# A change to a kernel

A Trainium2 kernel in raw Bass. Each change is traced through the code before it is run; then its result is given, and at the end why.

## The inputs

From the reference program:

~~~python
kernel_name = 'mk_decoder_postln_d1_seqx_r8_eb86b8'
~~~

The reference program's inputs, by name, type and shape:

~~~text
x: float32 [8, 128, 512]
ctx_4096: float32 [8, 128, 512]
mask_1x1xSxS2_ff0: float32 [1, 1, 128, 128]
L0_attn_w_in: float32 [1284, 512]
L0_attn_conv_w: float32 [768, 4]
L0_attn_conv_b: float32 [768]
L0_attn_A_log: float32 [4]
L0_attn_D: float32 [4]
L0_attn_dt_bias: float32 [4]
L0_attn_w_out: float32 [512, 512]
L0_attn_ln1_w: float32 [512]
L0_attn_ln2_w: float32 [512]
L0_attn_gate_w: float32 [1792, 512]
L0_attn_up_w: float32 [1792, 512]
L0_attn_down_w: float32 [512, 1792]
L0_xattn_Wq: float32 [4096, 512]
L0_xattn_Wk: float32 [1024, 512]
L0_xattn_Wv: float32 [1024, 512]
L0_xattn_Wo: float32 [512, 4096]
L0_xattn_q_norm_w: float32 [128]
L0_xattn_k_norm_w: float32 [128]
L0_ffn_router_w: float32 [4, 512]
L0_ffn_A: float32 [4, 16, 512]
L0_ffn_B: float32 [4, 512, 16]
~~~

## The kernel

This version passes the check below. Parts that the changes do not touch are left out, as marked.

~~~python
from contextlib import ExitStack
import concourse.bass as bass
from concourse import mybir
B, L, DM = 8, 128, 512
P = 128
KT = DM // P
HALF = 4
NTOK = HALF * L
NH, DSTATE, DCONV = 4, 128, 4
NCONV = 6
NPIECE = NCONV + NH
INTER = 1792
MLP_IT = INTER // (2 * P)
GROUPS, GH, HD = 8, 4, 128
NE, RANK = 4, 16
EPS = 1e-5
LORA_SCALE = 4.0
ATANH_TERMS = 8
def build_program(nc, x, ctx_t, mask, consts, chan, rows, w_dt, w_in, w_out, w_gu, w_dn,
                  w_q, w_kv, w_o, w_ra, w_b, out):
    fp32 = mybir.dt.float32
    f32r = mybir.dt.float32r
    bf16 = mybir.dt.bfloat16
    ALU = mybir.AluOpType
    ACT = mybir.ActivationFunctionType
    X = mybir.AxisListType.X
    ctx = ExitStack()
    with ctx:
        def sb(where, name, shape, dt=fp32):
            return where.enter_context(nc.sbuf_tensor(name, shape, dt))
        def sem(name):
            return ctx.enter_context(nc.semaphore(name))
        def f32(ap):
            return ap.bitcast(fp32)
        act_hi = sb(ctx, "act_hi", [P, KT, B * L], f32r)
        act_lo = sb(ctx, "act_lo", [P, KT, B * L], f32r)
        res = sb(ctx, "res", [P, B, DM])
# ... lines 38 to 42 left out
        ident, tri_half, strict = cst[:, 0:P], cst[:, P:2 * P], cst[:, 2 * P:3 * P]
# ... lines 44 to 57 left out
            wdt_hi = sb(m, "wdt_hi", [P, KT * NH], f32r)
            wdt_lo = sb(m, "wdt_lo", [P, KT * NH], f32r)
# ... lines 60 to 67 left out
            xbc = sb(m, "xbc", [P, 2, NCONV, NTOK])
            dt_row = sb(m, "dt_row", [NH, NTOK])
            diag_d = sb(m, "diag_d", [P, NH, L])
            zt = sb(m, "zt", [P, NH, B * L])
            xtok = sb(m, "xtok", [P, 2, P])
            md = sb(m, "md", [P, 2, NH, L])
            em = sb(m, "em", [P, 2, NH, L])
            att = sb(m, "att", [P, NH, L])
            yb = sb(m, "yb", [P, 2, NH, L])
            y_hi = sb(m, "y_hi", [P, 4, NH, L], f32r)
            y_lo = sb(m, "y_lo", [P, 4, NH, L], f32r)
# ... lines 79 to 118 left out
        bank = [ctx.enter_context(nc.psum_tensor(f"bank{i}", [P, 512], fp32)) for i in range(8)]
# ... lines 120 to 133 left out
        n_t, n_hi, n_lo, n_bn, n_mv = sem("n_t"), sem("n_hi"), sem("n_lo"), sem("n_bn"), sem("n_mv")
# ... lines 135 to 149 left out
        dt_mm, dt_ev, dt_t = sem("dt_mm"), sem("dt_ev"), sem("dt_t")
        dt_a, dt_exp_done, dt_done, diag_done = sem("dt_a"), sem("dt_exp_done"), sem("dt_done"), sem("diag_done")
        md_done, xt_mm, xt_ev, cum_mm, exp_done = (sem("md_done"), sem("xt_mm"), sem("xt_ev"),
                                                   sem("cum_mm"), sem("exp_done"))
        em_done, sc_mm, att_done, y_mm, y1_done = (sem("em_done"), sem("sc_mm"), sem("att_done"),
                                                   sem("y_mm"), sem("y1_done"))
        yhi_done, ylo_done = sem("yhi_done"), sem("ylo_done")
        o_mm, o_add = sem("o_mm"), sem("o_add")
# ... lines 158 to 174 left out
        OUT_COL = 0
        DN_COL, GU_COL = 2048, 3072
        WKV_COL = 0
        WQ_COL = [1024, 1536, 3072, 3584]
        WQ_SLOT = [1, 3, 4, 5]
        WO_COL = [2048, 2560, 4096, 4608]
        RAC = NE + NE * RANK
        def mamba_raw(p):
            return raw_b[:, (p - 4) * 512:(p - 3) * 512] if 4 <= p < 8 else raw_a[:, p % 8 * 512:(p % 8 + 1) * 512]
        @block.sync
        def _(sp_eng):
            def load_x(b):
                sp_eng.dma_start(res[:, b, :], x[b]).then_inc(ld_x[b], 16)
            def load_win(p):
                if p >= 8:
                    sp_eng.wait_ge(win_l, p - 7)
                sp_eng.dma_start(mamba_raw(p), w_in[p]).then_inc(ld_win[p % 8], 16)
# ... lines 192 to 221 left out
            def load_xre(b):
                if b >= 2:
                    sp_eng.wait_ge(x_add, b - 1)
                sp_eng.dma_start(xre[:, b % 2, :], x[b]).then_inc(ld_xre[b % 2], 16)
# ... lines 226 to 272 left out
        def _(pe):
            mm = nc.tensor.matmul
            def mm3(o, l_hi, l_lo, r_hi, r_lo, first, last):
                mm(o, l_hi, r_hi, start=first, stop=False)
                mm(o, l_hi, r_lo, start=False, stop=False)
                return mm(o, l_lo, r_hi, start=False, stop=last)
            def norm_t(i, banks):
                pe.wait_ge(n_x, i + 1)
                if i >= 2:
                    pe.wait_ge(n_lo, i - 1)
                for k in range(KT):
                    t = nc.tensor.transpose(banks[i % 2][:, k * P:(k + 1) * P],
                                            xn[:, i % 2, k * P:(k + 1) * P], ident)
                t.then_inc(n_t, 1)
            order = [(n, p) for n in range(2) for p in range(NPIECE)]
            def in_step(f):
                n, p = order[f]
                pe.wait_ge(win_l, p + 1)
                pe.wait_ge(n_lo, 4 * n + 4)
                if f >= 2:
                    pn, pp = order[f - 2]
                    if pp < NCONV:
                        pe.wait_ge(conv_ev, NCONV * pn + pp + 1)
                    else:
                        pe.wait_ge(z_out, NH * pn + pp - NCONV + 1)
                for k in range(KT):
                    c0 = p * 512 + k * P
                    tok = slice(n * NTOK, (n + 1) * NTOK)
                    t = mm3(bank[f % 2][:, :], w_hi[:, c0:c0 + P], w_lo[:, c0:c0 + P],
                            act_hi[:, k, tok], act_lo[:, k, tok], k == 0, k == KT - 1)
                t.then_inc(in_mm, 1)
            def dt_step(n):
                pe.wait_ge(dt_w, 2)
                if n:
                    pe.wait_ge(dt_a, 1)
                for k in range(KT):
                    t = mm3(bank[7][0:NH, :], wdt_hi[:, k * NH:(k + 1) * NH], wdt_lo[:, k * NH:(k + 1) * NH],
                            act_hi[:, k, n * NTOK:(n + 1) * NTOK], act_lo[:, k, n * NTOK:(n + 1) * NTOK],
                            k == 0, k == KT - 1)
                t.then_inc(dt_mm, 1)
            def dt_turn(n):
                pe.wait_ge(dt_ev, n + 1)
                for j in range(HALF):
                    t = nc.tensor.transpose(bank[7][:, j * NH:(j + 1) * NH], dt_row[:, j * L:(j + 1) * L],
                                            ident[0:NH, 0:NH])
                t.then_inc(dt_t, 1)
            def ssm1(b):
                n, tok = b // HALF, slice(b % HALF * L, (b % HALF + 1) * L)
                pe.wait_ge(conv_out, NCONV * n + NCONV)
                if b:
                    pe.wait_ge(xt_ev, b)
                nc.tensor.transpose(bank[5][:, 0:P], xbc[:, n, 0, tok], ident).then_inc(xt_mm, 1)
                pe.wait_ge(md_done, b + 1)
                if b:
                    pe.wait_ge(exp_done, b)
                mm(bank[2][:, :], strict, md[:, b % 2, :, :], start=True, stop=True).then_inc(cum_mm, 1)
                if b:
                    pe.wait_ge(att_done, b)
                mm(bank[3][:, :], xbc[:, n, 1, tok], xbc[:, n, 2:6, tok], start=True, stop=True).then_inc(sc_mm, 1)
            def ssm2(b):
                pe.wait_ge(att_done, b + 1)
                pe.wait_ge(xt_ev, b + 1)
                if b:
                    pe.wait_ge(y1_done, b)
                mm(bank[4][:, :], xtok[:, b % 2, :], att[:, :, :], start=True, stop=True).then_inc(y_mm, 1)
            def out_step(b):
                pe.wait_ge(wout_l, 4)
                pe.wait_ge(ylo_done, b + 1)
                if b >= 2:
                    pe.wait_ge(o_add, b - 1)
                for k in range(NH):
                    c0 = OUT_COL + k * 512
                    t = mm3(bank[6 + b % 2][:, :], y_hi[:, b % 4, k, :], y_lo[:, b % 4, k, :],
                            w_hi[:, c0:c0 + 512], w_lo[:, c0:c0 + 512], k == 0, k == NH - 1)
                t.then_inc(o_mm, 1)
            pe.wait_ge(ld_small[0], 16)
# ... lines 349 to 356 left out
                in_step(f)
            for i in range(4, 8):
                norm_t(i, (bank[2], bank[3]))
            for f in range(6, 10):
                in_step(f)
            dt_step(1)
            in_step(10)
            dt_turn(1)
            in_step(11)
            pe.wait_ge(n_lo, 8)
            ssm1(0)
            in_step(12)
            ssm2(0)
            ssm1(1)
            in_step(13)
            ssm2(1)
            ssm1(2)
            in_step(14)
            ssm2(2)
            ssm1(3)
            in_step(15)
            ssm2(3)
            in_step(16)
            pe.wait_ge(dt_a, 2)
            in_step(17)
            out_step(0)
            ssm1(4)
            out_step(1)
            in_step(18)
            ssm2(4)
            ssm1(5)
            out_step(2)
            in_step(19)
            ssm2(5)
            ssm1(6)
            out_step(3)
            pe.wait_ge(z_out, 8)
            norm_t(8, tb)
            ssm2(6)
            ssm1(7)
            norm_t(9, tb)
            out_step(4)
            norm_t(10, tb)
            ssm2(7)
            out_step(5)
            norm_t(11, tb)
            out_step(6)
            norm_t(12, tb)
            out_step(7)
            pe.wait_ge(y1_done, 8)
            def gu_step(c, k, n):
                m_i = 2 * n + k
                pe.wait_ge(gu_l, 4 * c + 2 * k + 2)
                if not (isinstance(c, int) and 4 * c + m_i < 2):
                    pe.wait_ge(h_done, 4 * c + m_i - 1)
                tok = slice(n * NTOK, (n + 1) * NTOK)
                for which in range(2):
                    o = bank[(2, 4)[m_i % 2] + which]
                    for kk in range(KT):
                        c0 = GU_COL + (2 * k + which) * 512 + kk * P
                        t = mm3(o[:, :], w_hi[:, c0:c0 + P], w_lo[:, c0:c0 + P],
                                act_hi[:, kk, tok], act_lo[:, kk, tok], kk == 0, kk == KT - 1)
                t.then_inc(gu_mm, 1)
            def dn_step(c, b):
                pe.wait_ge(hlo_done, 4 * c + 2 * (b // HALF) + 2)
                if b == 0:
                    pe.wait_ge(dn_l, 2 * c + 2)
                pe.wait_ge(o_add, 8 + 8 * c + b - 1)
                tok = slice(b * L, (b + 1) * L)
                for k in range(2):
                    c0 = DN_COL + k * 512
# ... lines 428 to 649 left out
        def _(act):
            A = nc.scalar.activation
            def square(i):
                if i < 8:
                    act.wait_ge(ld_x[i], 16)
                else:
                    act.wait_ge(o_add, i - 7)
                if i >= 1:
                    act.wait_ge(n_ssq, i)
                A(junk[:, :], res[:, i % 8, :], ACT.Square, accum_out=stat[:, i:i + 1]).then_inc(n_ssq, 1)
            def norm_hi(i, banks):
                act.wait_ge(n_t, i + 1)
                b = i % 8
                A(act_hi[:, :, b * L:(b + 1) * L], banks[i % 2][:, :].rearrange("p (k n) -> p k n", k=KT),
                  ACT.Copy).then_inc(n_hi, 1)
            def win_hi(p):
                act.wait_ge(ld_win[p % 8], 16 * (p // 8 + 1))
                A(w_hi[:, p * 512:(p + 1) * 512], mamba_raw(p), ACT.Copy).then_inc(win_h, 1)
            nb = (bank[2], bank[3])
            square(0)
            square(1)
            win_hi(0)
            norm_hi(0, nb)
            act.wait_ge(ld_small[3], 16)
            A(wdt_hi[:, :], wdt_raw[:, :], ACT.Copy).then_inc(dt_w, 1)
            square(2)
            norm_hi(1, nb)
            square(3)
            norm_hi(2, nb)
            win_hi(1)
            act.wait_ge(ld_small[1], 16)
            A(a2[:, :], row_sb[:, 2 * DM:2 * DM + NH], ACT.Exp).then_inc(setup_a, 1)
            norm_hi(3, nb)
            win_hi(2)
            win_hi(3)
            order = [(n, p) for n in range(2) for p in range(NPIECE)]
            def in_evac(f):
                n, p = order[f]
                act.wait_ge(in_mm, f + 1)
                if p < NCONV:
                    q = NCONV * n + p
                    if q == 0:
                        act.wait_ge(setup_v, 4)
                    if q >= 2:
                        act.wait_ge(conv_c, q - 1)
                    A(pre[:, q % 2, :, DCONV - 1:], bank[f % 2][:, :].rearrange("p (s n) -> p s n", s=HALF),
                      ACT.Copy)
                    if q >= 3:
                        act.wait_ge(conv_out, q - 2)
                    A(cbuf[:, q % 3, :], bank[f % 2][:, :], ACT.Identity,
                      bias=cw[:, NCONV * DCONV + p:NCONV * DCONV + p + 1],
                      scale=cw[:, p * DCONV + DCONV - 1:p * DCONV + DCONV]).then_inc(conv_ev, 1)
                else:
                    i = NH * n + p - NCONV
                    if i >= 1:
                        act.wait_ge(z_out, i)
                    A(th[:, 0, :], bank[f % 2][:, :], ACT.Tanh, scale=0.5).then_inc(z_th, 1)
            def conv_tanh(q):
                act.wait_ge(conv_c, q + 1)
                if q >= 2:
                    act.wait_ge(conv_out, q - 1)
                A(th[:, 1 + q % 2, :], cbuf[:, q % 3, :], ACT.Tanh).then_inc(conv_th, 1)
            def dt_evac(n):
                act.wait_ge(dt_mm, n + 1)
                if n:
                    act.wait_ge(dt_t, n)
                A(dt_row[:, :], bank[7][0:NH, :], ACT.Copy).then_inc(dt_ev, 1)
            def dt_exp(n):
                act.wait_ge(dt_a, n + 1)
                A(sp[:, 2, :], sp[:, 1, :], ACT.Exp).then_inc(dt_exp_done, 1)
            def x_evac(b):
                act.wait_ge(xt_mm, b + 1)
                if b >= 2:
                    act.wait_ge(y_mm, b - 1)
                A(xtok[:, b % 2, :], bank[5][:, 0:P], ACT.Copy).then_inc(xt_ev, 1)
            def decay(b):
                act.wait_ge(cum_mm, b + 1)
                if b == 0:
                    act.wait_ge(setup_v, 4)
                if b >= 2:
                    act.wait_ge(att_done, b - 1)
                for h in range(NH):
                    t = A(em[:, b % 2, h, :], bank[2][:, h * L:(h + 1) * L], ACT.Exp, scale=a2[:, h:h + 1])
                t.then_inc(exp_done, 1)
            def y_split(b):
                act.wait_ge(y1_done, b + 1)
                if b >= 4:
                    act.wait_ge(o_mm, b - 3)
                A(y_hi[:, b % 4, :, :], yb[:, b % 2, :, :], ACT.Copy).then_inc(yhi_done, 1)
# ... lines 739 to 757 left out
            square(7)
            in_evac(5)
            conv_tanh(4)
            for i in range(4, 8):
                norm_hi(i, nb)
            win_hi(9)
            in_evac(6)
            conv_tanh(5)
            for f in range(7, 10):
                in_evac(f)
            dt_evac(1)
            in_evac(10)
            dt_exp(1)
            in_evac(11)
            conv_tanh(6)
            x_evac(0)
            decay(0)
            in_evac(12)
            conv_tanh(7)
            x_evac(1)
            decay(1)
            in_evac(13)
            conv_tanh(8)
            y_split(0)
            x_evac(2)
            decay(2)
            in_evac(14)
            conv_tanh(9)
            y_split(1)
            x_evac(3)
            decay(3)
            def wout_hi(k):
                if k == 0:
                    act.wait_ge(ld_wout, 16)
                    act.wait_ge(in_mm, 14)
                A(w_hi[:, OUT_COL + k * 512:OUT_COL + (k + 1) * 512], raw_b[:, k * 512:(k + 1) * 512],
                  ACT.Copy).then_inc(wout_h, 1)
            for k in range(2):
                wout_hi(k)
            in_evac(15)
            conv_tanh(10)
            for k in range(2, 4):
                wout_hi(k)
            y_split(2)
            in_evac(16)
            conv_tanh(11)
            y_split(3)
            in_evac(17)
            x_evac(4)
            decay(4)
            square(8)
            in_evac(18)
            x_evac(5)
            decay(5)
            in_evac(19)
            y_split(4)
            square(9)
            square(10)
            y_split(5)
            tb = (bank[0], bank[1])
            def gu_hi(c, i):
                act.wait_ge(ld_gu, 16 * c + 16)
                if isinstance(c, int) and c == 0:
                    act.wait_ge(in_mm, 20)
                else:
                    act.wait_ge(gu_mm, 4 * c)
                A(w_hi[:, GU_COL + i * 512:GU_COL + (i + 1) * 512], raw_a[:, i * 512:(i + 1) * 512],
                  ACT.Copy).then_inc(gu_h, 1)
            def dn_hi(c, i):
                act.wait_ge(ld_dn, 16 * c + 16)
                if not (isinstance(c, int) and c == 0):
                    act.wait_ge(o_mm, 8 + 8 * c)
                A(w_hi[:, DN_COL + i * 512:DN_COL + (i + 1) * 512], raw_b[:, i * 512:(i + 1) * 512],
                  ACT.Copy).then_inc(dn_h, 1)
            x_evac(6)
            decay(6)
            gu_hi(0, 0)
            square(11)
            norm_hi(8, tb)
            gu_hi(0, 1)
            y_split(6)
            x_evac(7)
            decay(7)
            norm_hi(9, tb)
            gu_hi(0, 2)
            square(12)
            norm_hi(10, tb)
            y_split(7)
            gu_hi(0, 3)
            square(13)
            norm_hi(11, tb)
            square(14)
            norm_hi(12, tb)
            square(15)
            def silu(c, m_i):
                act.wait_ge(gu_mm, 4 * c + m_i + 1)
                if not (isinstance(c, int) and 4 * c + m_i < 2):
                    act.wait_ge(h_done, 4 * c + m_i - 1)
                A(sg[:, m_i % 2, :], bank[(2, 4)[m_i % 2]][:, :], ACT.Silu).then_inc(silu_done, 1)
# ... lines 857 to 992 left out
            def res_copy(i):
                act.wait_ge(n_x, i + 1)
                A(res[:, i - 16, :], xn[:, i % 2, :], ACT.Copy).then_inc(res_x, 1)
# ... lines 996 to 1021 left out
            def gate_exp(i):
                act.wait_ge(lg_done, i + 1)
                A(ge[:, 4 * i:4 * i + 4, :], ge[:, 4 * i:4 * i + 4, :], ACT.Exp).then_inc(f_exp, 1)
            def mt_evac(i):
                act.wait_ge(mt_mm, i + 1)
                A(midt[:, 4 * i:4 * i + 4, :], bank[(2, 7)[i]][0:NE * RANK, :].rearrange("p (b n) -> p b n", b=4),
                  ACT.Copy).then_inc(mt_ev, 1)
# ... lines 1029 to 1048 left out
        def _(pool):
            TT = nc.gpsimd.tensor_tensor
            def lo(dst, src, hi, done):
                TT(dst, src, f32(hi), ALU.subtract).then_inc(done, 1)
            def rsqrt(i):
                pool.wait_ge(n_var, i + 1)
                TT(rstd[:, i:i + 1], var[:, i:i + 1], pow_m[:, 0:1], ALU.pow).then_inc(n_rstd, 1)
            def win_rest(p):
                pool.wait_ge(win_h, p + 1)
                s = slice(p * 512, (p + 1) * 512)
                lo(w_lo[:, s], mamba_raw(p), w_hi[:, s], win_l)
# ... lines 1060 to 1073 left out
            def decay_in(b):
                pool.wait_ge(dt_done, b // HALF + 1)
                if b >= 2:
                    pool.wait_ge(em_done, b - 1)
                    pool.wait_ge(cum_mm, b - 1)
                TT(md[:, b % 2, :, :], dt_sb[:, b * NH:(b + 1) * NH].unsqueeze(2).to_broadcast([P, NH, L]),
                   tri_half.unsqueeze(1).to_broadcast([P, NH, L]), ALU.mult).then_inc(md_done, 1)
            def decay_out(b):
                pool.wait_ge(exp_done, b + 1)
                TT(em[:, b % 2, :, :], em[:, b % 2, :, :], md[:, b % 2, :, :], ALU.mult).then_inc(em_done, 1)
            def y_rest(b):
                pool.wait_ge(yhi_done, b + 1)
                lo(y_lo[:, b % 4, :, :], yb[:, b % 2, :, :], y_hi[:, b % 4, :, :], ylo_done)
# ... lines 1087 to 1091 left out
            def wout_rest(k):
                pool.wait_ge(wout_h, k + 1)
                s = slice(OUT_COL + k * 512, OUT_COL + (k + 1) * 512)
                lo(w_lo[:, s], raw_b[:, k * 512:(k + 1) * 512], w_hi[:, s], wout_l)
            for b in range(4):
                decay_out(b)
                decay_in(b + 2)
                if b:
                    y_rest(b - 1)
            wout_rest(0)
            wout_rest(1)
            y_rest(3)
            wout_rest(2)
            wout_rest(3)
            def gu_rest(c, i):
                pool.wait_ge(gu_h, 4 * c + i + 1)
                s = slice(GU_COL + i * 512, GU_COL + (i + 1) * 512)
                lo(w_lo[:, s], raw_a[:, i * 512:(i + 1) * 512], w_hi[:, s], gu_l)
            def dn_rest(c, i):
                pool.wait_ge(dn_h, 2 * c + i + 1)
                s = slice(DN_COL + i * 512, DN_COL + (i + 1) * 512)
                lo(w_lo[:, s], raw_b[:, i * 512:(i + 1) * 512], w_hi[:, s], dn_l)
            decay_out(4)
            decay_in(6)
            rsqrt(8)
            y_rest(4)
            decay_out(5)
            decay_in(7)
            rsqrt(9)
            rsqrt(10)
            y_rest(5)
            decay_out(6)
            gu_rest(0, 0)
            rsqrt(11)
            y_rest(6)
            decay_out(7)
            gu_rest(0, 1)
            rsqrt(12)
            gu_rest(0, 2)
            y_rest(7)
            gu_rest(0, 3)
            for i in range(13, 16):
                rsqrt(i)
            def add_x(b):
                pool.wait_ge(ld_xre[b % 2], 16 * (b // 2 + 1))
                pool.wait_ge(n_x, 9 + b)
                TT(res[:, b, :], res[:, b, :], xre[:, b % 2, :], ALU.add).then_inc(x_add, 1)
            def mlp_step(c):
                first, last = (isinstance(c, int) and c == x for x in (0, MLP_IT - 1))
# ... lines 1141 to 1159 left out
            def wkv_rest(g, i):
                pool.wait_ge(wkv_h, 2 * g + i + 1)
                s = slice(WKV_COL + i * 512, WKV_COL + (i + 1) * 512)
                lo(w_lo[:, s], raw_b[:, i * 512:(i + 1) * 512], w_hi[:, s], wkv_l)
            def wq_rest(g, h):
                pool.wait_ge(wq_h, 4 * g + h + 1)
                s = slice(WQ_COL[h], WQ_COL[h] + 512)
                lo(w_lo[:, s], raw_a[:, h * 512:(h + 1) * 512], w_hi[:, s], wq_l)
            def wo_rest(g, h):
                pool.wait_ge(wo_h, 4 * g + h + 1)
                s = slice(WO_COL[h], WO_COL[h] + 512)
                lo(w_lo[:, s], raw_b[:, h * 512:(h + 1) * 512], w_hi[:, s], wo_l)
# ... lines 1172 to 1186 left out
            def p_scale(g, jj):
                pool.wait_ge(p_rec, 8 * g + jj + 1)
                TT(pb[:, jj % 2, :, :], pb[:, jj % 2, :, :],
                   prec[:, jj % 2, :].unsqueeze(2).to_broadcast([P, GH, L]), ALU.mult).then_inc(p_norm, 1)
# ... lines 1191 to 1228 left out
        def _(dve):
            V = nc.vector
            TT, STT, TS = V.tensor_tensor, V.scalar_tensor_tensor, V.tensor_scalar
            count = [0]
            def link(ins):
                count[0] += 1
                ins.then_inc(vch, 1)
                dve.wait_ge(vch, count[0])
            def lo(dst, src, hi, done):
                TT(dst, src, f32(hi), ALU.subtract).then_inc(done, 1)
            def rms_var(i):
                dve.wait_ge(n_ssq, i + 1)
                TS(var[:, i:i + 1], stat[:, i:i + 1], 1.0 / DM, EPS, ALU.mult, ALU.add).then_inc(n_var, 1)
            def rms_x(i):
                dve.wait_ge(n_rstd, i + 1)
                if i == 0:
                    dve.wait_ge(ld_small[1], 16)
                if i >= 2:
                    dve.wait_ge(n_t, i - 1)
                STT(xn[:, i % 2, :], res[:, i % 8, :], rstd[:, i:i + 1],
                    row_sb[:, i // 8 * DM:(i // 8 + 1) * DM], ALU.mult, ALU.mult).then_inc(n_x, 1)
            def norm_lo(i, banks):
                dve.wait_ge(n_hi, i + 1)
                b = i % 8
                lo(act_lo[:, :, b * L:(b + 1) * L], banks[i % 2][:, :].rearrange("p (k n) -> p k n", k=KT),
                   act_hi[:, :, b * L:(b + 1) * L], n_lo)
# ... lines 1255 to 1259 left out
            rms_var(1)
            rms_x(0)
            rms_x(1)
            norm_lo(0, nb)
            rms_var(2)
            rms_x(2)
            norm_lo(1, nb)
            dve.wait_ge(dt_w, 1)
            TT(wdt_lo[:, :], wdt_raw[:, :], f32(wdt_hi[:, :]), ALU.subtract).then_inc(dt_w, 1)
            rms_var(3)
            rms_x(3)
            norm_lo(2, nb)
            dve.wait_ge(ld_small[2], 16)
            TS(cw[:, :], chan_sb[:, 0:NCONV * DCONV + NCONV], 0.5, None, ALU.mult)
            TS(d2[:, :], row_sb[:, 2 * DM + NH:2 * DM + 2 * NH], 0.5, None, ALU.mult).then_inc(setup_v, 1)
# ... lines 1275 to 1277 left out
            V.tensor_copy(sp[:, 6, 0:NH], row_sb[:, 2 * DM + 2 * NH:2 * DM + 3 * NH]).then_inc(setup_v, 1)
            def conv(q):
                p = q % NCONV
                dve.wait_ge(conv_ev, q + 1)
                c = cbuf[:, q % 3, :].rearrange("p (s n) -> p s n", s=HALF)
                for k in (2, 1, 0):
                    t = STT(c, pre[:, q % 2, :, k:k + L], cw[:, p * DCONV + k:p * DCONV + k + 1], c,
                            ALU.mult, ALU.add)
                    if k:
                        link(t)
                    else:
                        t.then_inc(conv_c, 1)
            def conv_silu(q):
                dve.wait_ge(conv_th, q + 1)
                STT(xbc[:, q // NCONV, q % NCONV, :], th[:, 1 + q % 2, :], 1.0, cbuf[:, q % 3, :],
                    ALU.add, ALU.mult).then_inc(conv_out, 1)
            def z_silu(i):
                n, h = i // NH, i % NH
                f = NPIECE * n + NCONV + h
                dve.wait_ge(z_th, i + 1)
                STT(zt[:, h, n * NTOK:(n + 1) * NTOK], th[:, 0, :], 1.0, bank[f % 2][:, :], ALU.add, ALU.mult)\
                    .then_inc(z_out, 1)
            def dt_in(n):
                dve.wait_ge(dt_t, n + 1)
                bias = sp[:, 6, 0:NH].unsqueeze(1).to_broadcast([P, HALF, NH])
                link(TT(sp[:, 0, :].rearrange("p (b h) -> p b h", h=NH),
                        bank[7][:, 0:HALF * NH].rearrange("p (b h) -> p b h", h=NH), bias, ALU.add))
                link(TS(sp[:, 1, :], sp[:, 0, :], 0.0, None, ALU.min))
                link(TS(sp[:, 0, :], sp[:, 0, :], 0.0, None, ALU.max))
                link(TT(sp[:, 3, :], sp[:, 1, :], sp[:, 0, :], ALU.subtract))
                V.tensor_copy(sp[:, 1, :], sp[:, 3, :]).then_inc(dt_a, 1)
            def dt_out(n):
                dve.wait_ge(dt_exp_done, n + 1)
                link(TS(sp[:, 3, :], sp[:, 2, :], 2.0, None, ALU.add))
                link(V.reciprocal(sp[:, 4, :], sp[:, 3, :]))
                link(TT(sp[:, 3, :], sp[:, 2, :], sp[:, 4, :], ALU.mult))
                link(TT(sp[:, 4, :], sp[:, 3, :], sp[:, 3, :], ALU.mult))
                link(TS(sp[:, 5, :], sp[:, 4, :], 2.0 / (2 * ATANH_TERMS + 1), None, ALU.mult))
                for k in range(ATANH_TERMS - 1, 0, -1):
                    link(STT(sp[:, 5, :], sp[:, 5, :], 2.0 / (2 * k + 1), sp[:, 4, :], ALU.add, ALU.mult))
                link(STT(sp[:, 5, :], sp[:, 5, :], 2.0, sp[:, 3, :], ALU.add, ALU.mult))
                TT(dt_sb[:, n * HALF * NH:(n + 1) * HALF * NH], sp[:, 5, :], sp[:, 0, :], ALU.add)\
                    .then_inc(dt_done, 1)
            def att_mul(b):
                dve.wait_ge(em_done, b + 1)
                dve.wait_ge(sc_mm, b + 1)
                if b:
                    dve.wait_ge(y_mm, b)
                else:
                    dve.wait_ge(diag_done, 1)
                link(TT(att[:, :, :], em[:, b % 2, :, :], bank[3][:, :].rearrange("p (h n) -> p h n", h=NH),
                        ALU.mult))
                TT(att[:, :, :], att[:, :, :], diag_d[:, :, :], ALU.add).then_inc(att_done, 1)
            def y_out(b):
                dve.wait_ge(y_mm, b + 1)
                if b >= 2:
                    dve.wait_ge(ylo_done, b - 1)
                dve.wait_ge(z_out, NH * (b // HALF) + NH)
                TT(yb[:, b % 2, :, :], zt[:, :, b * L:(b + 1) * L],
                   bank[4][:, :].rearrange("p (h n) -> p h n", h=NH), ALU.mult).then_inc(y1_done, 1)
            def add_res(i, b):
                dve.wait_ge(o_mm, i + 1)
                TT(res[:, b, :], res[:, b, :], bank[6 + b % 2][:, :], ALU.add).then_inc(o_add, 1)
            tb = (bank[0], bank[1])
            conv(0)
            conv(1)
            conv_silu(0)
            dt_in(0)
            rms_var(4)
            conv(2)
            conv_silu(1)
            rms_x(4)
            rms_var(5)
            dt_out(0)
            conv(3)
            conv_silu(2)
            rms_x(5)
            rms_var(6)
            conv(4)
            conv_silu(3)
            rms_var(7)
            norm_lo(4, nb)
            rms_x(6)
            norm_lo(5, nb)
            rms_x(7)
            norm_lo(6, nb)
            conv(5)
            conv_silu(4)
            norm_lo(7, nb)
            conv_silu(5)
            for i in range(4):
                z_silu(i)
            conv(6)
            dt_in(1)
            conv(7)
            conv_silu(6)
            dt_out(1)
            att_mul(0)
            conv(8)
            conv_silu(7)
            y_out(0)
            att_mul(1)
            conv(9)
            conv_silu(8)
            y_out(1)
            att_mul(2)
            conv(10)
            conv_silu(9)
            y_out(2)
            att_mul(3)
            conv(11)
            conv_silu(10)
            y_out(3)
            z_silu(4)
            conv_silu(11)
            z_silu(5)
            add_res(0, 0)
            rms_var(8)
            att_mul(4)
            add_res(1, 1)
            rms_x(8)
            z_silu(6)
            z_silu(7)
            y_out(4)
            att_mul(5)
            rms_var(9)
            add_res(2, 2)
            rms_x(9)
            rms_var(10)
            y_out(5)
            add_res(3, 3)
            att_mul(6)
            rms_var(11)
            norm_lo(8, tb)
            rms_x(10)
            y_out(6)
            norm_lo(9, tb)
            rms_x(11)
            att_mul(7)
            add_res(4, 4)
            rms_var(12)
            norm_lo(10, tb)
            y_out(7)
            rms_x(12)
            add_res(5, 5)
            rms_var(13)
            norm_lo(11, tb)
            add_res(6, 6)
            rms_x(13)
            rms_var(14)
            norm_lo(12, tb)
            add_res(7, 7)
            rms_x(14)
            rms_var(15)
            def ln_stats(i):
                b = i % 8
                if i >= 18:
                    dve.wait_ge(n_mv, i - 17)
                V.bn_stats(bst[:, i % 2, :], res[:, b, :]).then_inc(n_bn, 1)
                dve.wait_ge(n_bn, i - 15)
                V.bn_aggr(mv[:, i, :], bst[:, i % 2, :]).then_inc(n_mv, 1)
                dve.wait_ge(n_mv, i - 15)
                TS(var[:, i:i + 1], mv[:, i, 1:2], EPS, None, ALU.add).then_inc(n_var, 1)
# ... lines 1441 to 1451 left out
            def mlp_step(c):
# ... lines 1453 to 1469 left out
                for b in range(B):
                    if first:
                        dve.wait_ge(x_add, b + 1)
                    add_res(8 + 8 * c + b, b)
                    if last:
                        dve.wait_ge(o_add, 9 + 8 * c + b)
                        ln_stats(16 + b)
                        if b >= 1:
# ... lines 1478 to 1522 left out
            def softmax_rec(g, jj):
                dve.wait_ge(p_exp, 8 * g + jj + 1)
                V.reciprocal(prec[:, jj % 2, :], psum_[:, jj % 2, :]).then_inc(p_rec, 1)
            def pt_rest(g, jj):
                dve.wait_ge(pthi_done, 8 * g + jj + 1)
                lo(pt_lo[:, :], bank[4][:, :], pt_hi[:, :], ptlo_done)
            def ot_rest(g, jj):
                dve.wait_ge(othi_done, 8 * g + jj + 1)
                lo(ot_lo[:, :], bank[5][:, :], ot_hi[:, :], otlo_done)
            def add_out(g, jj):
                t_i = 8 * g + jj
                dve.wait_ge(d_mm, t_i + 1)
                TT(res[:, jj, :], res[:, jj, :], bank[6][:, :], ALU.add).then_inc(d_add, 1)
# ... lines 1536 to 1660 left out
_OUT = ((B, L, DM), "float32")
def kernel(x, ctx_4096, mask_1x1xSxS2_ff0, L0_attn_w_in, L0_attn_conv_w, L0_attn_conv_b, L0_attn_A_log,
# ... lines 1663 to 1669 left out
    def pieces(w, cols):
        n = w.shape[0] // cols
        return a(w).reshape(n, cols, KT, P).transpose(0, 3, 2, 1).reshape(n, P, KT * cols)
    w_in = a(L0_attn_w_in)
    cut = [0, 512, 1280, 1284]
    z, xbc, dt = (w_in[cut[i]:cut[i + 1]] for i in range(3))
# ... lines 1676 to 1707 left out
    args = {k: nc.dram_tensor(f"in_{k}", v.shape, mybir.dt.from_np(v.dtype), kind="ExternalInput").ap()
            for k, v in arrays.items()}
    o = nc.dram_tensor("out_0", _OUT[0], mybir.dt.float32, kind="ExternalOutput").ap()
# ... lines 1711 to 1714 left out
~~~

## The check

Each version is built for the chip and then run in the instruction-level simulator with its race detector on. The run must end, and the outputs must be finite and agree with the reference within bounds. A version can fail by a data race, a semaphore race, a deadlock, NaN or inf, wrong values, a read of memory that it has not written, or a refusal by the build. The simulator fills memory that was never written with NaN and refuses most reads of bytes that still belong to an earlier tile.

## Change 1, to the kernel above

~~~diff
--- before.py
+++ after.py
@@ -303,17 +303,18 @@
                 t.then_inc(in_mm, 1)
             def dt_step(n):
                 pe.wait_ge(dt_w, 2)
+                pe.wait_ge(n_lo, 4 * n + 4)
                 if n:
                     pe.wait_ge(dt_a, 1)
                 for k in range(KT):
-                    t = mm3(bank[7][0:NH, :], wdt_hi[:, k * NH:(k + 1) * NH], wdt_lo[:, k * NH:(k + 1) * NH],
+                    t = mm3(bank[6][0:NH, :], wdt_hi[:, k * NH:(k + 1) * NH], wdt_lo[:, k * NH:(k + 1) * NH],
                             act_hi[:, k, n * NTOK:(n + 1) * NTOK], act_lo[:, k, n * NTOK:(n + 1) * NTOK],
                             k == 0, k == KT - 1)
                 t.then_inc(dt_mm, 1)
             def dt_turn(n):
                 pe.wait_ge(dt_ev, n + 1)
                 for j in range(HALF):
-                    t = nc.tensor.transpose(bank[7][:, j * NH:(j + 1) * NH], dt_row[:, j * L:(j + 1) * L],
+                    t = nc.tensor.transpose(bank[6][:, j * NH:(j + 1) * NH], dt_row[:, j * L:(j + 1) * L],
                                             ident[0:NH, 0:NH])
                 t.then_inc(dt_t, 1)
             def ssm1(b):
@@ -321,28 +322,28 @@
                 pe.wait_ge(conv_out, NCONV * n + NCONV)
                 if b:
                     pe.wait_ge(xt_ev, b)
-                nc.tensor.transpose(bank[5][:, 0:P], xbc[:, n, 0, tok], ident).then_inc(xt_mm, 1)
+                nc.tensor.transpose(bank[7][:, 0:P], xbc[:, n, 0, tok], ident).then_inc(xt_mm, 1)
                 pe.wait_ge(md_done, b + 1)
                 if b:
                     pe.wait_ge(exp_done, b)
                 mm(bank[2][:, :], strict, md[:, b % 2, :, :], start=True, stop=True).then_inc(cum_mm, 1)
-                if b:
-                    pe.wait_ge(att_done, b)
-                mm(bank[3][:, :], xbc[:, n, 1, tok], xbc[:, n, 2:6, tok], start=True, stop=True).then_inc(sc_mm, 1)
+                if b >= 2:
+                    pe.wait_ge(att_done, b - 1)
+                mm(bank[3 + b % 2][:, :], xbc[:, n, 1, tok], xbc[:, n, 2:6, tok], start=True, stop=True).then_inc(sc_mm, 1)
             def ssm2(b):
                 pe.wait_ge(att_done, b + 1)
                 pe.wait_ge(xt_ev, b + 1)
                 if b:
                     pe.wait_ge(y1_done, b)
-                mm(bank[4][:, :], xtok[:, b % 2, :], att[:, :, :], start=True, stop=True).then_inc(y_mm, 1)
+                mm(bank[5][:, :], xtok[:, b % 2, :], att[:, :, :], start=True, stop=True).then_inc(y_mm, 1)
             def out_step(b):
                 pe.wait_ge(wout_l, 4)
                 pe.wait_ge(ylo_done, b + 1)
-                if b >= 2:
-                    pe.wait_ge(o_add, b - 1)
+                if b:
+                    pe.wait_ge(o_add, b)
                 for k in range(NH):
                     c0 = OUT_COL + k * 512
-                    t = mm3(bank[6 + b % 2][:, :], y_hi[:, b % 4, k, :], y_lo[:, b % 4, k, :],
+                    t = mm3(bank[6][:, :], y_hi[:, b % 4, k, :], y_lo[:, b % 4, k, :],
                             w_hi[:, c0:c0 + 512], w_lo[:, c0:c0 + 512], k == 0, k == NH - 1)
                 t.then_inc(o_mm, 1)
             pe.wait_ge(ld_small[0], 16)
@@ -357,52 +358,45 @@
                 in_step(f)
             for i in range(4, 8):
                 norm_t(i, (bank[2], bank[3]))
-            for f in range(6, 10):
-                in_step(f)
+                in_step(i + 2)
             dt_step(1)
             in_step(10)
             dt_turn(1)
+            ssm1(0)
             in_step(11)
-            pe.wait_ge(n_lo, 8)
-            ssm1(0)
+            ssm1(1)
             in_step(12)
             ssm2(0)
-            ssm1(1)
+            ssm1(2)
             in_step(13)
             ssm2(1)
-            ssm1(2)
+            ssm1(3)
             in_step(14)
             ssm2(2)
-            ssm1(3)
             in_step(15)
             ssm2(3)
             in_step(16)
+            ssm1(4)
+            in_step(17)
+            in_step(18)
+            ssm1(5)
+            in_step(19)
+            ssm2(4)
             pe.wait_ge(dt_a, 2)
-            in_step(17)
             out_step(0)
-            ssm1(4)
+            ssm1(6)
+            ssm2(5)
             out_step(1)
-            in_step(18)
-            ssm2(4)
-            ssm1(5)
+            ssm1(7)
+            ssm2(6)
             out_step(2)
-            in_step(19)
-            ssm2(5)
-            ssm1(6)
+            ssm2(7)
             out_step(3)
             pe.wait_ge(z_out, 8)
-            norm_t(8, tb)
-            ssm2(6)
-            ssm1(7)
-            norm_t(9, tb)
-            out_step(4)
-            norm_t(10, tb)
-            ssm2(7)
-            out_step(5)
-            norm_t(11, tb)
-            out_step(6)
+            for i in range(8, 12):
+                norm_t(i, tb)
+                out_step(i - 4)
             norm_t(12, tb)
-            out_step(7)
             pe.wait_ge(y1_done, 8)
             def gu_step(c, k, n):
                 m_i = 2 * n + k
@@ -421,7 +415,10 @@
                 pe.wait_ge(hlo_done, 4 * c + 2 * (b // HALF) + 2)
                 if b == 0:
                     pe.wait_ge(dn_l, 2 * c + 2)
-                pe.wait_ge(o_add, 8 + 8 * c + b - 1)
+                if b == 0:
+                    pe.wait_ge(o_add, 8 + 8 * c)
+                elif b >= 2:
+                    pe.wait_ge(o_add, 8 + 8 * c + b - 1)
                 tok = slice(b * L, (b + 1) * L)
                 for k in range(2):
                     c0 = DN_COL + k * 512
@@ -666,20 +663,19 @@
                 act.wait_ge(ld_win[p % 8], 16 * (p // 8 + 1))
                 A(w_hi[:, p * 512:(p + 1) * 512], mamba_raw(p), ACT.Copy).then_inc(win_h, 1)
             nb = (bank[2], bank[3])
-            square(0)
-            square(1)
+            for i in range(3):
+                square(i)
             win_hi(0)
             norm_hi(0, nb)
+            square(3)
+            norm_hi(1, nb)
+            win_hi(1)
+            norm_hi(2, nb)
             act.wait_ge(ld_small[3], 16)
             A(wdt_hi[:, :], wdt_raw[:, :], ACT.Copy).then_inc(dt_w, 1)
-            square(2)
-            norm_hi(1, nb)
-            square(3)
-            norm_hi(2, nb)
-            win_hi(1)
+            norm_hi(3, nb)
             act.wait_ge(ld_small[1], 16)
             A(a2[:, :], row_sb[:, 2 * DM:2 * DM + NH], ACT.Exp).then_inc(setup_a, 1)
-            norm_hi(3, nb)
             win_hi(2)
             win_hi(3)
             order = [(n, p) for n in range(2) for p in range(NPIECE)]
@@ -713,7 +709,7 @@
                 act.wait_ge(dt_mm, n + 1)
                 if n:
                     act.wait_ge(dt_t, n)
-                A(dt_row[:, :], bank[7][0:NH, :], ACT.Copy).then_inc(dt_ev, 1)
+                A(dt_row[:, :], bank[6][0:NH, :], ACT.Copy).then_inc(dt_ev, 1)
             def dt_exp(n):
                 act.wait_ge(dt_a, n + 1)
                 A(sp[:, 2, :], sp[:, 1, :], ACT.Exp).then_inc(dt_exp_done, 1)
@@ -721,7 +717,7 @@
                 act.wait_ge(xt_mm, b + 1)
                 if b >= 2:
                     act.wait_ge(y_mm, b - 1)
-                A(xtok[:, b % 2, :], bank[5][:, 0:P], ACT.Copy).then_inc(xt_ev, 1)
+                A(xtok[:, b % 2, :], bank[7][:, 0:P], ACT.Copy).then_inc(xt_ev, 1)
             def decay(b):
                 act.wait_ge(cum_mm, b + 1)
                 if b == 0:
@@ -758,62 +754,60 @@
             square(7)
             in_evac(5)
             conv_tanh(4)
-            for i in range(4, 8):
-                norm_hi(i, nb)
+            norm_hi(4, nb)
             win_hi(9)
             in_evac(6)
             conv_tanh(5)
-            for f in range(7, 10):
-                in_evac(f)
+            norm_hi(5, nb)
+            in_evac(7)
+            norm_hi(6, nb)
+            in_evac(8)
+            norm_hi(7, nb)
+            in_evac(9)
             dt_evac(1)
             in_evac(10)
-            dt_exp(1)
-            in_evac(11)
-            conv_tanh(6)
             x_evac(0)
             decay(0)
-            in_evac(12)
-            conv_tanh(7)
+            conv_tanh(6)
+            in_evac(11)
             x_evac(1)
             decay(1)
-            in_evac(13)
+            dt_exp(1)
+            conv_tanh(7)
+            in_evac(12)
+            x_evac(2)
+            decay(2)
             conv_tanh(8)
             y_split(0)
-            x_evac(2)
-            decay(2)
-            in_evac(14)
+            in_evac(13)
+            x_evac(3)
+            decay(3)
             conv_tanh(9)
             y_split(1)
-            x_evac(3)
-            decay(3)
+            in_evac(14)
+            conv_tanh(10)
+            y_split(2)
+            in_evac(15)
             def wout_hi(k):
                 if k == 0:
                     act.wait_ge(ld_wout, 16)
                     act.wait_ge(in_mm, 14)
                 A(w_hi[:, OUT_COL + k * 512:OUT_COL + (k + 1) * 512], raw_b[:, k * 512:(k + 1) * 512],
                   ACT.Copy).then_inc(wout_h, 1)
-            for k in range(2):
-                wout_hi(k)
-            in_evac(15)
-            conv_tanh(10)
-            for k in range(2, 4):
-                wout_hi(k)
-            y_split(2)
-            in_evac(16)
+            wout_hi(0)
+            wout_hi(1)
             conv_tanh(11)
             y_split(3)
-            in_evac(17)
+            in_evac(16)
+            wout_hi(2)
+            wout_hi(3)
             x_evac(4)
             decay(4)
-            square(8)
+            in_evac(17)
             in_evac(18)
             x_evac(5)
             decay(5)
             in_evac(19)
-            y_split(4)
-            square(9)
-            square(10)
-            y_split(5)
             tb = (bank[0], bank[1])
             def gu_hi(c, i):
                 act.wait_ge(ld_gu, 16 * c + 16)
@@ -829,26 +823,26 @@
                     act.wait_ge(o_mm, 8 + 8 * c)
                 A(w_hi[:, DN_COL + i * 512:DN_COL + (i + 1) * 512], raw_b[:, i * 512:(i + 1) * 512],
                   ACT.Copy).then_inc(dn_h, 1)
+            gu_hi(0, 0)
+            y_split(4)
+            square(8)
             x_evac(6)
             decay(6)
-            gu_hi(0, 0)
-            square(11)
-            norm_hi(8, tb)
             gu_hi(0, 1)
-            y_split(6)
+            y_split(5)
+            square(9)
             x_evac(7)
             decay(7)
-            norm_hi(9, tb)
             gu_hi(0, 2)
-            square(12)
-            norm_hi(10, tb)
+            y_split(6)
+            square(10)
             y_split(7)
             gu_hi(0, 3)
-            square(13)
-            norm_hi(11, tb)
-            square(14)
+            for i in range(8, 12):
+                square(i + 3)
+                norm_hi(i, tb)
+            square(15)
             norm_hi(12, tb)
-            square(15)
             def silu(c, m_i):
                 act.wait_ge(gu_mm, 4 * c + m_i + 1)
                 if not (isinstance(c, int) and 4 * c + m_i < 2):
@@ -1093,13 +1087,19 @@
                 pool.wait_ge(wout_h, k + 1)
                 s = slice(OUT_COL + k * 512, OUT_COL + (k + 1) * 512)
                 lo(w_lo[:, s], raw_b[:, k * 512:(k + 1) * 512], w_hi[:, s], wout_l)
-            for b in range(4):
-                decay_out(b)
-                decay_in(b + 2)
-                if b:
-                    y_rest(b - 1)
+            decay_out(0)
+            decay_in(2)
+            decay_out(1)
+            decay_in(3)
+            decay_out(2)
+            y_rest(0)
+            decay_out(3)
+            y_rest(1)
+            decay_in(4)
+            y_rest(2)
             wout_rest(0)
             wout_rest(1)
+            decay_in(5)
             y_rest(3)
             wout_rest(2)
             wout_rest(3)
@@ -1113,24 +1113,22 @@
                 lo(w_lo[:, s], raw_b[:, i * 512:(i + 1) * 512], w_hi[:, s], dn_l)
             decay_out(4)
             decay_in(6)
-            rsqrt(8)
-            y_rest(4)
             decay_out(5)
             decay_in(7)
+            gu_rest(0, 0)
+            y_rest(4)
+            rsqrt(8)
+            decay_out(6)
+            gu_rest(0, 1)
+            y_rest(5)
             rsqrt(9)
+            decay_out(7)
+            gu_rest(0, 2)
+            y_rest(6)
             rsqrt(10)
-            y_rest(5)
-            decay_out(6)
-            gu_rest(0, 0)
-            rsqrt(11)
-            y_rest(6)
-            decay_out(7)
-            gu_rest(0, 1)
-            rsqrt(12)
-            gu_rest(0, 2)
             y_rest(7)
             gu_rest(0, 3)
-            for i in range(13, 16):
+            for i in range(11, 16):
                 rsqrt(i)
             def add_x(b):
                 pool.wait_ge(ld_xre[b % 2], 16 * (b // 2 + 1))
@@ -1260,15 +1258,15 @@
             rms_var(1)
             rms_x(0)
             rms_x(1)
+            rms_var(2)
             norm_lo(0, nb)
-            rms_var(2)
             rms_x(2)
+            rms_var(3)
             norm_lo(1, nb)
+            rms_x(3)
+            norm_lo(2, nb)
             dve.wait_ge(dt_w, 1)
             TT(wdt_lo[:, :], wdt_raw[:, :], f32(wdt_hi[:, :]), ALU.subtract).then_inc(dt_w, 1)
-            rms_var(3)
-            rms_x(3)
-            norm_lo(2, nb)
             dve.wait_ge(ld_small[2], 16)
             TS(cw[:, :], chan_sb[:, 0:NCONV * DCONV + NCONV], 0.5, None, ALU.mult)
             TS(d2[:, :], row_sb[:, 2 * DM + NH:2 * DM + 2 * NH], 0.5, None, ALU.mult).then_inc(setup_v, 1)
@@ -1301,7 +1299,7 @@
                 dve.wait_ge(dt_t, n + 1)
                 bias = sp[:, 6, 0:NH].unsqueeze(1).to_broadcast([P, HALF, NH])
                 link(TT(sp[:, 0, :].rearrange("p (b h) -> p b h", h=NH),
-                        bank[7][:, 0:HALF * NH].rearrange("p (b h) -> p b h", h=NH), bias, ALU.add))
+                        bank[6][:, 0:HALF * NH].rearrange("p (b h) -> p b h", h=NH), bias, ALU.add))
                 link(TS(sp[:, 1, :], sp[:, 0, :], 0.0, None, ALU.min))
                 link(TS(sp[:, 0, :], sp[:, 0, :], 0.0, None, ALU.max))
                 link(TT(sp[:, 3, :], sp[:, 1, :], sp[:, 0, :], ALU.subtract))
@@ -1325,7 +1323,7 @@
                     dve.wait_ge(y_mm, b)
                 else:
                     dve.wait_ge(diag_done, 1)
-                link(TT(att[:, :, :], em[:, b % 2, :, :], bank[3][:, :].rearrange("p (h n) -> p h n", h=NH),
+                link(TT(att[:, :, :], em[:, b % 2, :, :], bank[3 + b % 2][:, :].rearrange("p (h n) -> p h n", h=NH),
                         ALU.mult))
                 TT(att[:, :, :], att[:, :, :], diag_d[:, :, :], ALU.add).then_inc(att_done, 1)
             def y_out(b):
@@ -1334,101 +1332,103 @@
                     dve.wait_ge(ylo_done, b - 1)
                 dve.wait_ge(z_out, NH * (b // HALF) + NH)
                 TT(yb[:, b % 2, :, :], zt[:, :, b * L:(b + 1) * L],
-                   bank[4][:, :].rearrange("p (h n) -> p h n", h=NH), ALU.mult).then_inc(y1_done, 1)
-            def add_res(i, b):
+                   bank[5][:, :].rearrange("p (h n) -> p h n", h=NH), ALU.mult).then_inc(y1_done, 1)
+            def add_res(i, b, o):
                 dve.wait_ge(o_mm, i + 1)
-                TT(res[:, b, :], res[:, b, :], bank[6 + b % 2][:, :], ALU.add).then_inc(o_add, 1)
+                TT(res[:, b, :], res[:, b, :], bank[o][:, :], ALU.add).then_inc(o_add, 1)
             tb = (bank[0], bank[1])
             conv(0)
             conv(1)
             conv_silu(0)
             dt_in(0)
-            rms_var(4)
             conv(2)
             conv_silu(1)
+            rms_var(4)
+            conv(3)
+            conv_silu(2)
             rms_x(4)
             rms_var(5)
-            dt_out(0)
-            conv(3)
-            conv_silu(2)
+            conv(4)
+            conv_silu(3)
             rms_x(5)
             rms_var(6)
-            conv(4)
-            conv_silu(3)
+            conv(5)
+            norm_lo(4, nb)
+            conv_silu(4)
+            rms_x(6)
             rms_var(7)
-            norm_lo(4, nb)
-            rms_x(6)
+            z_silu(0)
+            conv_silu(5)
             norm_lo(5, nb)
             rms_x(7)
+            z_silu(1)
             norm_lo(6, nb)
-            conv(5)
-            conv_silu(4)
+            z_silu(2)
             norm_lo(7, nb)
-            conv_silu(5)
-            for i in range(4):
-                z_silu(i)
+            z_silu(3)
+            dt_out(0)
             conv(6)
+            conv_silu(6)
             dt_in(1)
+            att_mul(0)
             conv(7)
-            conv_silu(6)
+            conv_silu(7)
+            att_mul(1)
+            conv(8)
+            conv_silu(8)
+            y_out(0)
+            att_mul(2)
+            conv(9)
+            conv_silu(9)
+            y_out(1)
+            att_mul(3)
+            conv(10)
+            conv_silu(10)
+            y_out(2)
             dt_out(1)
-            att_mul(0)
-            conv(8)
-            conv_silu(7)
-            y_out(0)
-            att_mul(1)
-            conv(9)
-            conv_silu(8)
-            y_out(1)
-            att_mul(2)
-            conv(10)
-            conv_silu(9)
-            y_out(2)
-            att_mul(3)
             conv(11)
-            conv_silu(10)
             y_out(3)
             z_silu(4)
             conv_silu(11)
             z_silu(5)
-            add_res(0, 0)
+            z_silu(6)
+            att_mul(4)
+            z_silu(7)
+            att_mul(5)
+            y_out(4)
+            add_res(0, 0, 6)
+            y_out(5)
             rms_var(8)
-            att_mul(4)
-            add_res(1, 1)
+            att_mul(6)
+            add_res(1, 1, 6)
             rms_x(8)
-            z_silu(6)
-            z_silu(7)
-            y_out(4)
-            att_mul(5)
             rms_var(9)
-            add_res(2, 2)
+            y_out(6)
+            att_mul(7)
+            add_res(2, 2, 6)
             rms_x(9)
             rms_var(10)
-            y_out(5)
-            add_res(3, 3)
-            att_mul(6)
+            y_out(7)
+            add_res(3, 3, 6)
+            rms_x(10)
             rms_var(11)
             norm_lo(8, tb)
-            rms_x(10)
-            y_out(6)
+            add_res(4, 4, 6)
+            rms_x(11)
+            rms_var(12)
             norm_lo(9, tb)
-            rms_x(11)
-            att_mul(7)
-            add_res(4, 4)
-            rms_var(12)
+            add_res(5, 5, 6)
+            rms_var(13)
             norm_lo(10, tb)
-            y_out(7)
             rms_x(12)
-            add_res(5, 5)
-            rms_var(13)
+            add_res(6, 6, 6)
+            rms_var(14)
             norm_lo(11, tb)
-            add_res(6, 6)
             rms_x(13)
-            rms_var(14)
+            add_res(7, 7, 6)
+            rms_var(15)
             norm_lo(12, tb)
-            add_res(7, 7)
             rms_x(14)
-            rms_var(15)
             def ln_stats(i):
                 b = i % 8
                 if i >= 18:
@@ -1470,7 +1470,7 @@
                 for b in range(B):
                     if first:
                         dve.wait_ge(x_add, b + 1)
-                    add_res(8 + 8 * c + b, b)
+                    add_res(8 + 8 * c + b, b, 6 + b % 2)
                     if last:
                         dve.wait_ge(o_add, 9 + 8 * c + b)
                         ln_stats(16 + b)
~~~

### Trace

1. The hunks in order:
   - PE: `dt_step` gains `n_lo, 4 * n + 4` and moves with `dt_turn` from bank 7 to 6. The x transpose moves from bank 5 to 7, scores from 3 to `3 + b % 2` with `att_done, b - 1`, and y from 4 to 5. `out_step` uses only bank 6, with `o_add, b`.
   - PE order: the second half of the mamba phase is reordered and the bare `n_lo, 8` wait goes. `dn_step` loses its wait for b == 1 and has `8 + 8 * c` at b == 0.
   - ACT: startup reordered, `dt_evac` and `x_evac` banks follow, `norm_hi(4..7)` interleaved, `dt_exp(1)`, `wout_hi`, `gu_hi`, `y_split` and `square` moved.
   - Pool: `decay_in/out`, `y_rest`, `gu_rest`, `rsqrt` reordered.
   - DVE: startup reordered, banks follow, `add_res` takes a bank, `dt_out(0)` moves behind `z_silu(3)`, the rest reordered.

2. Bank 6. `dt_step(0)`, `dt_evac(0)`, `dt_turn(0)` and `dt_in(0)` are chained by `dt_mm`, `dt_ev` and `dt_t`. `dt_step(1)` waits `dt_a` 1, incremented behind the linked bank read. `dt_turn(1)` waits `dt_ev` 2. Does `out_step(0)` overwrite what `dt_in(1)` reads? `pe.wait_ge(dt_a, 2)` stands just before it. `out_step(b)` for b = 1..7 waits `o_add` b, which is the add of b-1 from bank 6.

3. `dn_step` at b = 1 has no `o_add` wait. For c = 0, b = 0 waits 8, so all eight mamba adds are done; bank 7 was last read by `x_evac(7)`, and `ssm2(7)` on PE waited `xt_ev` 8. For c = 1, b = 0 waits 16, which covers the bank 7 add of b = 7. At b = 2, `8 + 8c + 1` covers b = 0; at b = 7, `8 + 8c + 6` covers b = 5. Each bank is free. Part of `dn_step` is left out.

4. Banks 3 and 4. `ssm1(0)` writes 3, `ssm1(1)` writes 4 unwaited, `ssm1(2)` writes 3 after `att_done` 1, and `ssm1(7)` writes 4 after 6, the read of b = 5. `att_mul` reads `bank[3 + b % 2]`. Is the removed `n_lo, 8` needed for banks 2 and 3? `dt_step(1)` and `in_step(10)` both wait 8 before `ssm1(0)`.

5. Banks 5 and 7. `ssm2(b)` waits `y1_done` b before rewriting bank 5. `ssm1(b)` waits `xt_ev` b before rewriting bank 7. `gu_step` takes banks 2 to 5 after `y1_done` 8; DVE issues `y_out(7)` after `att_mul(7)`, and `ssm2(7)` itself waited `att_done` 8.

6. Single buffers. `sp`: `dt_out(0)` waits `dt_exp_done` 1 and precedes `dt_in(1)`, so plane 1 is not overwritten under `dt_exp(0)`. `dt_exp(1)` waits `dt_a` 2, behind the reads of plane 2. The Trainium skill's ScalarE/VectorE queue is strict FIFO, but its same-engine read-after-write warning matters; the dependent steps use `link`. `dt_row` is held by `dt_t` 1. `att` by `y_mm` b, `xtok` by `y_mm` b-1, `em` by `att_done` b-1, `md` by `em_done` and `cum_mm` b-1, `yb` by `ylo_done` b-1: these waits all remain.

7. Startup cycle? DVE `rms_var(2)` needs `square(2)`, issued before `norm_hi(0)`. `rms_var(3)` needs `square(3)`, which follows `norm_hi(0)`, whose inputs are `n_x` 1 and a transpose. `norm_lo(2)` needs `norm_hi(2)`, before the ACT `dt_w`; DVE's `dt_w` wait comes after. No loop.

8. Steps 4 to 9. DVE `norm_lo(4)` needs ACT `norm_hi(4)`, behind `conv_tanh(4)` (`conv_c` 5, given by `conv(4)`), and `norm_t(4)` (`n_x` 5, earlier). `z_silu(0)` needs `in_step(6)`, after `norm_t(4)` only. `norm_t(5)` needs `n_x` 6, from `rms_x(5)`. `norm_t(6)` needs `n_x` 7 and `n_lo` 5, both before. `in_step(8)` needs `z_out` 1, `in_evac(8)` `z_out` 2, `norm_t(7)` `n_x` 8 and `n_lo` 6, `in_step(9)` `z_out` 2. All are met by earlier DVE entries.

9. `dt_out(0)` is now after `rms_x(7)` and `z_silu(3)`. Pool's `decay_in(0)` waits `dt_done` 1. Would a later pool `rsqrt(7)` or `win_rest(9)` close a loop? Those calls sit in left-out lines; their order relative to `decay_in(0)` is not printed. `decay_in` is defined after lines 1060 to 1073, so only lines 1087 to 1091 could hold them behind it. This stays a residual risk.

10. Middle run, b = 0..3. `ssm1(0)` needs `conv_out` 6 and `md_done` 1. ACT then runs `decay(0)`, `conv_tanh(6)` (`conv(6)` comes from `in_evac(10)`), `in_evac(11)`. `att_mul(1)` needs `y_mm` 1: `ssm2(0)` follows `in_step(12)`, needing `conv_ev` 7. `conv(8)` needs `in_evac(12)`, behind `dt_exp(1)` and `conv_tanh(7)`, whose `dt_a` 2 and `conv_c` 8 are earlier on DVE. `att_mul(2)` needs `decay_out(2)`, behind `decay_in(3)` (`em_done` 2, `cum_mm` 2), and `ssm2(1)` after `in_step(13)`. `att_mul(3)` needs `em_done` 4, with `y_rest(0)` before it needing `y_split(0)`, which `y_out(0)` releases earlier. `y_out(3)` needs `ylo_done` 2: `y_rest(1)` precedes `decay_in(4)`. `decay_in(4)` needs `dt_out(1)`, placed before `y_out(3)`.

11. b = 4, 5. ACT's `x_evac(4)` stands before `in_evac(17)` and needs `conv_out` 12. DVE `conv_silu(11)` waits only `conv_tanh(11)` and follows `z_silu(4)`, released by `in_evac(16)`; `z_silu(5)` comes after. So the possible loop does not close. `ssm1(5)` needs `md_done` 6, after `wout_rest(1)`, and its ACT casts are earlier. `in_evac(18)` precedes `x_evac(5)`; DVE `z_silu(6)` precedes `att_mul(4)`, and `decay(4)` was issued earlier. `in_step(19)` needs `z_out` 6.

12. b = 6, 7. Pool holds `decay_out(6)` behind `rsqrt(8)`; `rms_var(8)` precedes `att_mul(6)`, and `square(8)` needs `o_add` 1 from `add_res(0, 0, 6)`, earlier. `rsqrt(9)` before `decay_out(7)` needs `square(9)`, hence `o_add` 2; `add_res(1)` and `rms_var(9)` precede `att_mul(7)`. ACT `y_split(6)` needs `y1_done` 7 and `o_mm` 3: `out_step(2)` follows `ssm2(6)`, which needs `att_done` 7. `y_split(7)` needs `o_mm` 4; `out_step(3)` needs only `o_add` 3.

13. Tail. `rms_x(10)` needs `n_t` 9; `norm_t(8)` follows `out_step(3)` and `z_out` 8. `square(11)` needs `o_add` 4, `rms_x(11)` needs `n_t` 10 with `n_lo` 8 and `n_x` 10. `add_res(5)` needs `out_step(5)` after `norm_t(9)`. `rms_var(13)` needs `square(13)`, before `norm_hi(10)`, with `o_add` 6. `square(15)` needs `o_add` 8 before `norm_hi(12)`, and `add_res(7)` precedes `norm_lo(12)`. It ends.

14. Weight overwrites: `wout_hi` keeps `in_mm` 14 (pieces 0 to 3 last used by `in_step(13)`), and `gu_hi` keeps `in_mm` 20. Load guards are partly left out and unchanged. `add_res` callers in the printed code all pass a bank.

15. No fault follows from the printed lines. The riskiest new access is `out_step(0)` on bank 6 after `dt_in(1)`, closed by `pe.wait_ge(dt_a, 2)`. The remaining doubt is a deadlock through the unprinted pool order in step 9. The forecast is a pass.

Verdict before the run: it passes the check (chance of passing: 86 in 100).

### Result

The version passed the check.

## Why change 1 passed

A near version failed with a data race:

~~~text
RaceCondition: Single-core race (core 0)
READ(act_hi) without proper synchronization with prior op WRITE(act_hi) which is Activation instruction #49, but this READ is only synchronized with Activation instructions through #48.
Prior Instruction I-2829 : ACT Activation wait:S[n_t]>=7 out=[dt.float32r@act_hi_set+768:[[4096, 128], [1024, 4], [1, 128]]] in=[dt.float32@bank2_set:[[512, 128], [1, 512]], 0, 1, 0] func=ActivationFunctionType.Copy  update:S[n_hi]++1
[cut]
~~~

From that version to this one:

~~~diff
--- before.py
+++ after.py
@@ -304,4 +304,5 @@
             def dt_step(n):
                 pe.wait_ge(dt_w, 2)
+                pe.wait_ge(n_lo, 4 * n + 4)
                 if n:
                     pe.wait_ge(dt_a, 1)
~~~

The weakest point is `dt_step(1)` on PE, which reads `act_hi` and `act_lo` for tokens 512 to 1023, the blocks of `norm_hi(4)` to `norm_hi(7)` and `norm_lo(4)` to `norm_lo(7)`. Before the change, `in_step(9)` covered it indirectly. It waits `z_out` 2, which implies `in_evac(7)` and `z_silu(1)`, and both stood behind all four `norm_hi` and `norm_lo` calls.

The change interleaves these. ACT now runs `in_evac(7)`, `norm_hi(6)`, `in_evac(8)`, `norm_hi(7)`, and DVE puts `z_silu(1)` before `norm_lo(6)`. `z_out` 2 then covers ACT only up to `in_evac(7)`. `in_step(10)` waits `n_lo` 8 but follows `dt_step(1)`.

The added `pe.wait_ge(n_lo, 4 * n + 4)` gives 8 for n = 1. Each `norm_lo(i)` waits `n_hi` i + 1, so `n_lo` 8 covers both tensors.

The near version lacks only that line. Its message names the write at offset 768 (6 * 128) with `n_t` >= 7, which is `norm_hi(6)`, Activation #49. The read is synchronized through #48, which fits `in_evac(7)`. The message does not print the reader, but the code fixes it: the added line is the only difference, and `in_step(10)`, the next reader of these blocks on PE, waits `n_lo` 8 itself, so the line newly protects only `dt_step(1)`. The rule comes from the message: a read must be synchronized with the prior write. What a chip does is not run.

The trace in hindsight. The forecast was right. One wording in step 12 is too strong: `out_step(3)` does not need "only `o_add` 3", since it also waits `wout_l` 4 and `ylo_done` 4 and stands behind `ssm2(7)`; none of these closes a loop. However, the deciding hazard was not examined. Step 4 records that "`dt_step(1)` and `in_step(10)` both wait 8", which is correct, but uses it only for banks 2 and 3. No step asks what orders the `act_hi` and `act_lo` reads of `dt_step(1)`, and step 15 names bank 6 as the riskiest access. Step 8 recounts `in_step(9)` at `z_out` 2 correctly without noting that this value no longer covers `norm_hi(6)`. Steps 3, 9 and 14 touch left-out lines; the pass settles in the simulator step 9's doubt about a Pool-order deadlock.

To carry over. When evacuations are interleaved with the writes of a shared operand, recount for every reader whether the semaphore value it inherited from an earlier step still lies behind all those writes. Here that reader is `dt_step(1)`, issued before the next step that waits for them.
